# A change to a kernel

A Trainium2 kernel in Tile for eight cores. Each change is traced through the code before it is run; then its result is given, and at the end why.

## The inputs

From the reference program:

~~~python
kernel_name = 'mk_vit_tower_cls_d1_tok_img1024_r4_56a1a1'
~~~

The reference program's inputs, by name, type and shape, before any split over the cores:

~~~text
x: bfloat16 [8, 256, 64, 2]
cls_tok: bfloat16 [1, 1, 256]
L0_tok_log_dt: bfloat16 [256]
L0_tok_inv_A_real: bfloat16 [256, 64]
L0_tok_A_imag: bfloat16 [256, 64]
L0_tok_B_ri: bfloat16 [256, 64, 2]
L0_attn_in_proj_w: bfloat16 [1024, 256]
L0_attn_conv_w: bfloat16 [512, 1, 4]
L0_attn_conv_b: bfloat16 [512]
L0_attn_x_proj_w: bfloat16 [33, 512]
L0_attn_dt_proj_w: bfloat16 [512, 1]
L0_attn_dt_proj_b: bfloat16 [512]
L0_attn_A_log: bfloat16 [512, 16]
L0_attn_D: bfloat16 [512]
L0_attn_out_proj_w: bfloat16 [256, 512]
L0_attn_ln_gamma: bfloat16 [256]
L0_attn_ln_beta: bfloat16 [256]
L0_ffn_w_g: bfloat16 [256, 8]
L0_ffn_c_fc: bfloat16 [8, 256, 1024]
L0_ffn_c_proj: bfloat16 [8, 1024, 256]
~~~

## The kernel

This version passes the check below. Parts that the changes do not touch are left out, as marked.

~~~python
from contextlib import ExitStack
import numpy as np
import ml_dtypes
import concourse.bass as bass
import concourse.tile as tile
from concourse import mybir
F32 = mybir.dt.float32
BF = mybir.dt.bfloat16
ALU = mybir.AluOpType
ACT = mybir.ActivationFunctionType
ALL = ("core_a", "core_b", "hbm")
GROUPS = [list(range(8))]
L = 257
CH = [(0, 65), (65, 129), (129, 193), (193, 257)]
# ... lines 15 to 25 left out
def _tables(nc):
# ... lines 27 to 37 left out
    return dict(
# ... lines 39 to 41 left out
        iota8=nc.inline_tensor(np.broadcast_to(np.arange(8, dtype=np.float32), (128, 8)).copy(), name="c_iota8"),
# ... lines 43 to 47 left out
def _body(tc, ins, outs):
    nc = tc.nc
    out = outs[0]
    V, S, G, T, D = nc.vector, nc.scalar, nc.gpsimd, nc.tensor, nc.sync
    tb = _tables(nc)
    with ExitStack() as es:
        cst = es.enter_context(tc.sbuf_pool(name="cst", bufs=1))
        wrk = es.enter_context(tc.sbuf_pool(name="wrk", bufs=2))
        wp = es.enter_context(tc.sbuf_pool(name="wp", bufs=1, side="right"))
        ps2 = es.enter_context(tc.psum_pool(name="ps2", bufs=2))
        ps1 = es.enter_context(tc.psum_pool(name="ps1", bufs=1))
        fp_ = tc.sbuf_pool(name="fp", bufs=1, side="right")
        fpool = fp_.__enter__()
        kp = tc.sbuf_pool(name="kp", bufs=1)
        kpool = kp.__enter__()
        def bank(tag):
            pool = ps1 if tag in ("py", "pz") else ps2
# ... lines 65 to 70 stand in the diff
        S.dma_start(out=xk[:], in_=ins["x"].rearrange("(j c) h n r -> (c h) j (n r)", j=2))
        D.dma_start(out=prm[:, 128:256], in_=ins["L0_tok_B_ri"][:, :, :].rearrange("h n r -> h (n r)"))
        def cw_(shape, dt, name):
# ... lines 74 to 80 stand in the diff
        D.dma_start(out=alog[:], in_=ins["L0_attn_A_log"][:, :].rearrange("(t p) n -> p t n", p=128))
        xpw = cw_([33, 512], BF, "xpw")
        D.dma_start(out=xpw[:], in_=ins["L0_attn_x_proj_w"][:, :])
        rows = cw_([1, 3, 512], BF, "rows")
        D.dma_start(out=rows[:, 0, :], in_=ins["L0_attn_conv_b"][:].rearrange("(o d) -> o d", o=1))
        D.dma_start(out=rows[:, 1, :], in_=ins["L0_attn_dt_proj_w"][:, :].rearrange("d o -> o d"))
        D.dma_start(out=rows[:, 2, :], in_=ins["L0_attn_dt_proj_b"][:].rearrange("(o d) -> o d", o=1))
        clsr = cw_([1, 256], BF, "clsr")
        D.dma_start(out=clsr[:], in_=ins["cls_tok"][0])
        wo = cw_([128, 2, 512], BF, "wo")
        D.dma_start(out=wo[:], in_=ins["L0_attn_out_proj_w"][:, :].rearrange("(t p) d -> p t d", p=128))
        dsk = cw_([128, 4], BF, "dsk")
        D.dma_start(out=dsk[:], in_=ins["L0_attn_D"][:].rearrange("(t p) -> p t", p=128))
        gbb = cst.tile([128, 2, 256], BF, name="gbb")
        D.dma_start(out=gbb[:, 0, :], in_=ins["L0_attn_ln_gamma"][:].rearrange("(o d) -> o d", o=1).to_broadcast([128, 256]))
        D.dma_start(out=gbb[:, 1, :], in_=ins["L0_attn_ln_beta"][:].rearrange("(o d) -> o d", o=1).to_broadcast([128, 256]))
        wgb = cw_([128, 2, 8], BF, "wgb")
        D.dma_start(out=wgb[:], in_=ins["L0_ffn_w_g"][:, :].rearrange("(t p) e -> p t e", p=128))
        sele = cst.tile([16, 8], BF, name="sele")
        D.dma_start(out=sele[:], in_=tb["sele"][:])
        s2 = cst.tile([16, 16], F32, name="s2")
        D.dma_start(out=s2[:], in_=tb["s2"][:])
        iota8 = cst.tile([128, 8], F32, name="iota8")
        D.dma_start(out=iota8[:], in_=tb["iota8"][:])
        pid = nc.sync.partition_id()
        rkm = cst.tile([16, 8], F32, name="rkm")
# ... lines 107 to 114 left out
        ones_f = kpool.tile([128, 128], F32, name="ones_f")
        G.memset(ones_f[:], 1.0)
        ident = cst.tile([128, 128], F32, name="ident")
        identb = cst.tile([128, 128], BF, name="identb")
        def diag(dst, src, n):
            G.affine_select(out=dst, in_=src.unsqueeze(2).to_broadcast([128, n, 128]),
                            pattern=[[0, n], [-1, 128]], compare_op=ALU.is_equal, fill=0.0,
                            base=0, channel_multiplier=1)
        diag(identb[:].unsqueeze(1), ones_f[:, 0:1], 1)
        diag(ident[:].unsqueeze(1), ones_f[:, 0:1], 1)
        eps = cst.tile([128, 1], F32, name="eps")
        G.memset(eps[:], 1e-5)
        onesr = cst.tile([1, L], BF, name="onesr")
        G.memset(onesr[:], 1.0)
# ... lines 129 to 143 stand in the diff
        cwh = kt([128, 16], "cwh")
        G.tensor_scalar_mul(cwh[:], cw[:].rearrange("p t k -> p (t k)"), 0.5)
        dconv = kt([128, 16, 128], "dconv", BF)
        for i in range(4):
            diag(dconv[:, 4 * i:4 * i + 4], cwh[:, 4 * i:4 * i + 4], 4)
        pq = bank("mm")
# ... lines 150 to 159 stand in the diff
        for hh in range(2):
            o = slice(64 * hh, 64 * hh + 64)
            for j in range(2):
# ... lines 163 to 170 stand in the diff
        zz = kt([128, 2, 16], "zz")
        V.tensor_mul(zz[:], z[:], z[:])
        sm = kt([128, 16], "sm")
        V.tensor_add(sm[:], zz[:, 0], zz[:, 1])
        den = kt([128, 16], "den")
        V.scalar_tensor_tensor(den[:], z[:, 0], -2.0, sm[:], ALU.mult, ALU.add)
        V.tensor_scalar_add(den[:], den[:], 1.0)
        rden = kt([128, 16], "rden")
        V.reciprocal(rden[:], den[:])
        V.tensor_scalar(sm[:], sm[:], -1.0, 1.0, ALU.mult, ALU.add)
        da = kt([128, 2, 16], "da")
# ... lines 182 to 188 stand in the diff
        S.mul(halfI[:], ident[:], 0.5)
        An = cst.tile([128, 4, NS], F32, name="An")
        S.activation(An[:], alog[:], ACT.Exp)
        dA_w = cst.tile([128, 4 * NS, 128], BF, name="dA_w")
        dD = cst.tile([128, 4, 128], BF, name="dD")
        def dA_diag(ts_):
            for t in ts_:
                diag(dA_w[:, t * NS:(t + 1) * NS], An[:, t], NS)
        hb = fpool.tile([1, 512], BF, name="hb")
        S.mul(hb[:], rows[:, 0, :], 0.5)
        dtb = fpool.tile([1, 512], BF, name="dtb")
# ... lines 200 to 239 stand in the diff
            def __init__(self, E, h0, nh, w):
                self.E, self.h0, self.nh = E, h0, nh
                self.Pl = kt([128, 2, nh, 33], "Pl" + w)
                self.Pr = kt([128, 2, nh, 64], "Pr" + w, F32R)
                self.t = kt([128, 2, 2, nh, 32], "t" + w)
                self.G01 = kt([128, 2, nh, 2, 8], "G01" + w)
                self.Gr = kt([128, 2, nh, 4, 8], "Gr" + w, F32R)
                self.t2 = kt([128, 2, 2, nh, 16], "t2" + w)
                self.hi = kt([128, 4, 2, nh], "hi" + w)
            def cmul(self, dst, src, m, n, conj=False, t=None):
                E, nh = self.E, self.nh
                t = self.t if t is None else t
                ta = t[:, 0, :, :, 0:n]
                tb_ = t[:, 1, :, :, 0:n]
                bc = lambda r: m[:, r].unsqueeze(2).unsqueeze(1).to_broadcast([128, 2, nh, n])
                E.tensor_tensor(ta, src, bc(0), ALU.mult)
                E.tensor_tensor(tb_, src, bc(1), ALU.mult)
                s0, s1 = (ALU.add, ALU.subtract) if conj else (ALU.subtract, ALU.add)
                E.tensor_tensor(dst(0), ta[:, 0], tb_[:, 1], s0)
                E.tensor_tensor(dst(1), ta[:, 1], tb_[:, 0], s1)
            def square(self, dst, src):
                E, nh = self.E, self.nh
                a, b = self.hi[:, 2], self.hi[:, 3]
                E.tensor_tensor(a, src, src[:, 0:1].to_broadcast([128, 2, nh]), ALU.mult)
                E.tensor_tensor(b[:, 0], src[:, 1], src[:, 1], ALU.mult)
                E.tensor_tensor(dst[:, 0], a[:, 0], b[:, 0], ALU.subtract)
                E.tensor_scalar_mul(dst[:, 1], a[:, 1], 2.0)
            def g0(self):
                hs_ = slice(self.h0, self.h0 + self.nh)
                self.cmul(lambda r: self.G01[:, r, :, 0, :], xs[:, :, hs_], B2[:, :, hs_], 8)
            def powers(self):
                E, P = self.E, self.Pl
                hs_ = slice(self.h0, self.h0 + self.nh)
# ... lines 273 to 280 left out
            def last(self):
                E, nh, P = self.E, self.nh, self.Pl
                t2 = self.t[:, :, :, :, 0:31]
                bc = lambda m, r, n: m[:, r].unsqueeze(2).unsqueeze(1).to_broadcast([128, 2, nh, n])
                E.tensor_tensor(t2[:, 0], P[:, :, :, 1:32], bc(P[:, :, :, 32], 0, 31), ALU.mult)
                self.square(self.hi[:, 0], P[:, :, :, 32])
                E.tensor_tensor(t2[:, 1], P[:, :, :, 1:32], bc(P[:, :, :, 32], 1, 31), ALU.mult)
                self.cmul(lambda r: self.G01[:, r, :, 1, :], self.G01[:, :, :, 0, :], self.hi[:, 0], 8, conj=True, t=self.t2)
                self.square(self.hi[:, 1], self.hi[:, 0])
                E.tensor_tensor(self.Pr[:, 0, :, 33:64], t2[:, 0, 0], t2[:, 1, 1], ALU.subtract)
# ... lines 291 to 298 stand in the diff
                    hp = self.h0 // 2 + j
                    if True:
                        o = slice(64 * hh, 64 * hh + 64)
                        for r in range(2):
                            T.matmul(pk[hh][:, 64 * hp:64 * hp + 64],
                                     lhsT=self.Pr[o, r, 2 * j:2 * j + 2, :].rearrange("p h b -> p (h b)"),
                                     rhs=self.Gr[o, r, 2 * j:2 * j + 2].rearrange("p h a c -> p (h a c)"),
                                     start=(r == 0), stop=(r == 1))
        cg = Chain(G, 12, 4, "g")
# ... lines 308 to 315 stand in the diff
            cv.mms(hh)
            cg.mms(hh)
        ks = kt([128, 32, 16], "ks")
        for hh in range(2):
            for q in range(2):
                o = slice(64 * q, 64 * q + 64)
                (V.tensor_copy if hh == 0 else S.copy)(
                    ks[o, :, 8 * hh:8 * hh + 8].rearrange("p ac h -> p h ac"),
                    pk[hh][o].rearrange("p (h q ac) -> p h q ac", h=8, q=2)[:, :, q])
        ptr = bank("mm")
        for a in range(4):
            T.transpose(ptr[:, 128 * a:128 * a + 128], ks[:, 8 * a:8 * a + 8].rearrange("p c h -> p (c h)"), ident[:])
        kts = kt([128, 2, 4, 64], "kts")
# ... lines 329 to 334 stand in the diff
            (recv,) = cc.sems
            inc = cc.remote_dma_broadcast_einops(
                kall[:].rearrange("p q d -> p (q d)"), kts[:].rearrange("p q a b -> p (q a b)"),
                remote_sem=recv, rearrange="R (S h) f -> S (R h) f", sizes={"S": 8})
# ... lines 339 to 360 stand in the diff
        for q in range(2):
            V.bn_stats(st6[:, q], kall[:, q])
            V.bn_aggr(mv[:, q], st6[:, q])
        rs = fpool.tile([128, 2], F32, name="rs")
        S.activation(rs[:], mv[:, :, 1], ACT.Ln, bias=eps[:])
        S.activation(rs[:], rs[:], ACT.Exp, scale=-0.5)
        S.preload_act_table_set("exp_and_others")
        for q in range(2):
            V.tensor_scalar(tok[:, q, 0], kall[:, q], mv[:, q, 0:1], rs[:, q:q + 1], ALU.subtract, ALU.mult)
        pxn = bank("mm")
        for q in range(2):
            for t in range(2):
                T.transpose(pxn[:, 256 * q + 128 * t:256 * q + 128 * t + 128],
                            tok[:, q, 0, 128 * t:128 * t + 128], ident[:])
        pxv_ = pxn[:].rearrange("p (q t k) -> p t k q", q=2, t=2)
        S.copy(xnb[:, :, 4:68].rearrange("p t (k q) -> p t k q", q=2), pxv_[:, :, 0:32])
        V.tensor_copy(xnb[:, :, 68:260].rearrange("p t (k q) -> p t k q", q=2), pxv_[:, :, 32:128])
        G.tensor_tensor(tok[:, :, 1], kall[:], gbb[:, 1:2, :].to_broadcast([128, 2, 256]), ALU.add)
        for c in range(4):
            for q in range(2):
                r0 = 1 if c == 0 else 0
                D.dma_start(out=tokq[r0 + q:r0 + q + 63:2, c], in_=tok[32 * c:32 * c + 32, q])
        kp.__exit__(None, None, None)
        sp_ = tc.sbuf_pool(name="sp", bufs=1, reuse_waits="tile")
        spool = sp_.__enter__()
        xc = cst.tile([128, 4, L], BF, name="xc")
        gz = cst.tile([128, 4, L], BF, name="gz")
        dt = cst.tile([128, 4, L], BF, name="dt")
        u = cst.tile([128, 4, L], BF, name="u")
        xd = cst.tile([32, L], BF, name="xd")
        def group_banks(n):
            k = 512 // n
            if k >= 4:
                b = bank("h1")
                return [(b[:, n * i:n * i + n]) for i in range(4)], [(0, 4, b[:, 0:4 * n].rearrange("p (t l) -> p t l", t=4))]
# ... lines 396 to 402 stand in the diff
                es_ = slice(128 * i, 128 * i + 128)
                T.matmul(blk[i], lhsT=hb[:, es_], rhs=onesr[:, 0:n], start=True, stop=False)
                for k in range(4):
                    for kk in range(2):
                        T.matmul(blk[i], lhsT=wc[:, kk, k, es_], rhs=xnb[:, kk, k + l0:k + l1],
                                 start=False, stop=(k == 3 and kk == 1))
# ... lines 409 to 431 stand in the diff
                S.activation(ab[:], g, ACT.Abs)
# ... lines 433 to 439 stand in the diff
                for (a, b, g, ab) in fin:
                    V.tensor_tensor(u[:, a:b, l0:l1], dt[:, a:b, l0:l1], xc[:, a:b, l0:l1], ALU.mult)
            return done
        def front_z(l0, l1):
            n = l1 - l0
            blk, grp = group_banks(n)
            for i in range(4):
                for kk in range(2):
                    T.matmul(blk[i], lhsT=wz[:, kk, 128 * i:128 * i + 128], rhs=xnb[:, kk, 3 + l0:3 + l1],
                             start=(kk == 0), stop=(kk == 1))
            fin = []
            for (a, b, g) in grp:
                th = fpool.tile([128, b - a, n], F32, name="thz", tag="thz", bufs=2)
                S.activation(th[:], g, ACT.Tanh)
                fin.append((gz[:, a:b, l0:l1], th[:], g))
            def done():
                for (o_, th, g) in fin:
                    V.scalar_tensor_tensor(o_, th, 1.0, g, ALU.add, ALU.mult)
            return done
# ... lines 459 to 465 left out
        def bc_store():
            D.dma_start(out=scr.rearrange("c r l -> r c l"), in_=xd[:, 65:257].rearrange("r (c l) -> r c l", c=3))
        def bc_load(c):
            for g in range(2):
                D.dma_start(out=bcs[c % 2][:, g, :, 2:66],
                            in_=scr[c - 1:c, 16 * g:16 * g + 16].to_broadcast([128, NS, 64]))
        def prep_bc0(g, ev):
            l0, l1 = CH[0]
            bc = bcs[0]
            for a in range(2):
                p_ = bank("sc")
                for k in range(8):
                    r_ = 16 * g + 8 * a + k
                    T.matmul(p_[:, 64 * k:64 * k + 64], lhsT=identb[0:32, r_:r_ + 1].to_broadcast([32, 128]),
                             rhs=xd[:, 1:65], start=True, stop=True)
                ev(bc[:, g, 8 * a:8 * a + 8, 2:66], p_[:].rearrange("p (n l) -> p n l", l=64))
            if g == 0:
                p_ = bank("mm")
                T.matmul(p_[:, 0:32], lhsT=xd[:, 0:1].to_broadcast([32, 128]), rhs=identb[0:32, 0:32],
                         start=True, stop=True)
                V.tensor_copy(bc[:, :, :, 1], p_[:, 0:32].rearrange("p (g n) -> p g n", g=2))
        def prep_dA(c, t):
            l0, l1 = CH[c]
            dA = dAs[(4 * c + t) % NB]
            for a in range(2):
                p_ = bank("sc")
                for k in range(8):
                    T.matmul(p_[:, 64 * k:64 * k + 64], lhsT=dA_w[:, t * NS + 8 * a + k, :],
                             rhs=dt[:, t, l1 - 64:l1], start=True, stop=True)
                S.activation(dA[:, 8 * a:8 * a + 8, 2:66], p_[:].rearrange("p (n l) -> p n l", l=64), ACT.Exp)
        def prep_dB(c, t, E=G):
            l0, l1 = CH[c]
            q0 = l1 - 64
            dB, bc = dBs[(4 * c + t) % NDB], bcs[c % 2]
            E.tensor_tensor(dB[:, :, 2:66], u[:, t, q0:l1].unsqueeze(1).to_broadcast([128, NS, 64]),
                            bc[:, 0, :, 2:66], ALU.mult)
            if c == 0:
                E.tensor_tensor(dB[:, :, 1:2], u[:, t, 0:1].unsqueeze(1).to_broadcast([128, NS, 1]),
                                bc[:, 0, :, 1:2], ALU.mult)
        def carry(c, t):
            if c:
                s_ = 4 * c + t
                G.tensor_copy(dBs[s_ % NDB][:, :, 1:2], hs[(s_ - 4) % 5][:, :, 65:66])
        chs = {}
        def scan(c, t):
            s_ = 4 * c + t
            flat = lambda x: x[:].rearrange("p a b -> p (a b)")
            h, bc = hs[s_ % 5], bcs[c % 2]
            V.tensor_tensor_scan(flat(h), flat(dAs[s_ % NB]), flat(dBs[s_ % NDB]), 0.0, ALU.mult, ALU.add)
        def cmulh(c, t):
            s_ = 4 * c + t
            h, bc = hs[s_ % 5], bcs[c % 2]
            chh = wrk.tile([128, NS, 66], BF, name="chh")
            V.tensor_tensor(chh[:, :, 2:66], h[:, :, 2:66], bc[:, 1, :, 2:66], ALU.mult)
            if c == 0:
                V.tensor_tensor(chh[:, :, 1:2], h[:, :, 1:2], bc[:, 1, :, 1:2], ALU.mult)
            chs[s_] = chh
        def reduce_n(c, t):
            l0, l1 = CH[c]
            n = l1 - l0
            if t == 0:
                pys[c] = bank("py")
            o_ = pys[c][:, n * t:n * t + n]
            chh = chs.pop(4 * c + t)
            T.matmul(o_, lhsT=dD[:, t, :], rhs=xc[:, t, l0:l1], start=True, stop=False)
            for k in range(NS):
                T.matmul(o_, lhsT=identb[:], rhs=chh[:, k, (1 if c == 0 else 2):66], start=False, stop=(k == NS - 1))
# ... lines 533 to 564 left out
        def tail2c(c):
# ... lines 566 to 570 left out
            p_ = bank("mm")
# ... lines 572 to 574 left out
        def tail3(c, ev):
# ... lines 576 to 582 left out
            for t in range(2):
                T.matmul(pl[0:n, 0:8], lhsT=x3T[:, t], rhs=wg[:, t], start=(t == 0), stop=(t == 1))
            st[c] = pl
        def tail3b(c, E):
            l0, l1 = CH[c]
# ... lines 588 to 593 left out
            E.tensor_tensor(dl[0:n], m8[0:n, 1:2], m8[0:n, 0:1], ALU.subtract)
# ... lines 595 to 597 left out
        def tail4(c, E):
            l0, l1 = CH[c]
            n = l1 - l0
            dl, i8f = st.pop(c)
            thr_ = wrk.tile([65, 1], F32, name="thr_")
            S.activation(thr_[0:n], dl[0:n], ACT.Tanh, scale=0.5)
            pp = wrk.tile([65, 2], F32, name="pp")
            E.tensor_scalar(pp[0:n, 0:1], thr_[0:n], -0.5, 0.5, ALU.mult, ALU.add)
            E.tensor_scalar(pp[0:n, 1:2], thr_[0:n], 0.5, 0.5, ALU.mult, ALU.add)
            mwt = wrk.tile([65, 2, 16], F32, name="mwt")
            for k in range(2):
                E.tensor_scalar(mwt[0:n, 0, 8 * k:8 * k + 8], iota8[0:n], i8f[0:n, k:k + 1], None, ALU.is_equal)
                E.tensor_scalar(mwt[0:n, 1, 8 * k:8 * k + 8], iota8[0:n], i8f[0:n, k:k + 1], pp[0:n, k:k + 1],
                                ALU.is_equal, ALU.mult)
            st[c] = mwt
        def tail5(c, ev):
            l0, l1 = CH[c]
            n = l1 - l0
            mwt = st.pop(c)
            pm = bank("mm")
            for k in range(2):
                T.transpose(pm[0:16, 66 * k:66 * k + n], mwt[0:n, k, :], ident[0:n, 0:n])
            ev(mw[:, :, l0:l1], pm[0:16, 0:132].rearrange("p (k l) -> p k l", k=2)[:, :, 0:n])
        def expert(c, e):
            l0, l1 = CH[c]
            n = l1 - l0
            g_ = wrk.tile([128, 8, n], BF, name="g_", tag="g_")
            fs = 8 if n * 8 <= 512 else 4
            for f0 in range(0, 8, fs):
                p_ = bank("h1")
                for f in range(fs):
                    for t in range(2):
                        T.matmul(p_[:, n * f:n * f + n], lhsT=fcw[e][:, t, 128 * (f0 + f):128 * (f0 + f) + 128],
                                 rhs=xt[:, t, l0:l1], start=(t == 0), stop=(t == 1))
# ... lines 632 to 638 stand in the diff
            if e % 2 == 0:
                pzs[c] = bank("pz")
            pz = pzs[c]
            for m in range(2):
                w = 2 * (e % 2) + m
# ... lines 644 to 649 stand in the diff
        def moe(c, es_):
            for e in es_:
                expert(c, e)
                if e > 0:
                    proj(c, e - 1)
# ... lines 655 to 660 stand in the diff
            G.memset(t_[:, :, 0:2], 0.0)
# ... lines 662 to 730 stand in the diff
            if c < 3:
# ... lines 732 to 770 stand in the diff
        zer = ep.tile([16, L], F32, name="zer")
        G.memset(zer[:], 0.0)
        cum = ep.tile([16, L], F32, name="cum")
        V.tensor_tensor_scan(cum[:], mw[:, 0, :], zer[:], 0.0, ALU.add, ALU.add)
        cnt = cst.tile([16, 1], F32, name="cnt")
        V.tensor_copy(cnt[:], cum[:, L - 1:L])
        call = cst.tile([16, 8, 1], F32, name="call")
        with tc.collective(replica_groups=GROUPS, shared_outs=[call[:]], sems=1) as cc:
# ... lines 779 to 785 stand in the diff
        T.matmul(po[0:16, 0:8], lhsT=ident[0:16, 0:16], rhs=cm[:], start=True, stop=False)
        T.matmul(po[0:16, 0:8], lhsT=s2[:], rhs=call[:].rearrange("p r o -> p (r o)"), start=False, stop=True)
        off = cst.tile([16, 1], F32, name="off")
        V.tensor_reduce(off[:], po[0:16, 0:8], mybir.AxisListType.X, ALU.add)
        thr = cst.tile([16, 1], F32, name="thr")
        V.tensor_scalar(thr[:], off[:], -1.0, CAP, ALU.mult, ALU.add)
        wk = cst.tile([16, L], BF, name="wk")
        V.scalar_tensor_tensor(wk[:], cum[:], thr[:], mw[:, 1, :], ALU.is_le, ALU.mult)
        def weights(c):
            l0, l1 = CH[c]
            n = l1 - l0
            wbc = ep.tile([128, 8, 66], BF, name="wbc", tag="wbc", bufs=2)
            for a in range(2):
                pw = bank("sc")
                for e in range(4):
                    T.matmul(pw[:, n * e:n * e + n], lhsT=sele[:, 4 * a + e:4 * a + e + 1].to_broadcast([16, 128]),
# ... lines 802 to 820 stand in the diff
                inc = cc.remote_dma_broadcast_einops(fa[:], fo[:], remote_sem=recv, repeat="R p f -> S p R f")
# ... lines 822 to 828 stand in the diff
~~~

## The check

Each version is built for the chip and then run in the instruction-level simulator with its race detector on. The run must end, and the outputs must be finite and agree with the reference within bounds. A version can fail by a data race, a semaphore race, a deadlock, NaN or inf, wrong values, a read of memory that it has not written, or a refusal by the build. The simulator fills memory that was never written with NaN and refuses most reads of bytes that still belong to an earlier tile. Tile gives a tile its slot at its first write; tiles of one tag take their slots in the order in which the code first writes them, while other ready work may be reordered; a deadlock over slots is found when the kernel is built.

## Change 1, to the kernel above

~~~diff
--- before.py
+++ after.py
@@ -65,6 +65,7 @@
             return pool.tile([128, 512], F32, name=tag, tag=tag)
         prm = kpool.tile([32, 257], BF, name="prm")
         xk = kpool.tile([128, 2, 128], BF, name="xk")
+        S.preload_act_table_set("exp_and_others")
         D.dma_start(out=prm[:, 256:257], in_=ins["L0_tok_log_dt"][:].rearrange("(h o) -> h o", o=1))
         D.dma_start(out=prm[:, 0:64], in_=ins["L0_tok_inv_A_real"][:, :])
         S.dma_start(out=prm[:, 64:128], in_=ins["L0_tok_A_imag"][:, :])
@@ -74,7 +75,6 @@
             return kpool.tile(shape, dt, name=name)
         cw = cw_([128, 4, 4], BF, "cw")
         S.dma_start(out=cw[:], in_=ins["L0_attn_conv_w"][:, :, :].rearrange("(t p) o k -> p t (o k)", p=128))
-        S.preload_act_table_set("exp_and_others")
         wi = cw_([128, 8, 256], BF, "wi")
         D.dma_start(out=wi[:], in_=ins["L0_attn_in_proj_w"][:, :].rearrange("(t p) d -> p t d", p=128))
         alog = cw_([128, 4, NS], BF, "alog")
@@ -129,15 +129,15 @@
         def newton(var, p, k, pool, tag, E=None):
             E = E or V
             t_ = pool.tile([128, 4], F32, name="nw" + tag, tag="nw" + tag)
-            ve, y, a = t_[0:p, 0:1], t_[0:p, 1:2], t_[0:p, 2:3]
+            ve, y, a, hv = (t_[0:p, i:i + 1] for i in range(4))
             I32 = mybir.dt.int32
             V.tensor_scalar_add(ve, var, 1e-5)
             V.tensor_scalar(y.bitcast(I32), ve.bitcast(I32), 1, None, ALU.logical_shift_right)
+            E.tensor_scalar(hv, ve, -0.5, None, ALU.mult)
             E.tensor_scalar(y.bitcast(I32), y.bitcast(I32), -1.0, float(0x5F3759DF), ALU.mult, ALU.add)
             for _ in range(2):
-                E.tensor_scalar(a, ve, y, y, ALU.mult, ALU.mult)
-                E.tensor_scalar(a, a, -0.5, 1.5, ALU.mult, ALU.add)
-                E.tensor_tensor(y, y, a, ALU.mult)
+                E.tensor_scalar(a, hv, y, y, ALU.mult, ALU.mult)
+                E.tensor_scalar(y, a, 1.5, y, ALU.add, ALU.mult)
             return y
         def kt(shape, name, dt=F32):
             return kpool.tile(shape, dt, name=name)
@@ -150,10 +150,17 @@
         pqv = pq[:, 0:80].rearrange("p (q h) -> p q h", q=5)
         srcs = [prm[:, 256:257].to_broadcast([32, 64]), prm[:, 0:64], prm[:, 64:128], prm[:, 128:256:2],
                 prm[:, 129:256:2]]
-        for q, s_ in enumerate(srcs):
-            for hh in range(2):
-                o = slice(64 * hh, 64 * hh + 64)
-                T.matmul(pqv[o, q, :], lhsT=s_, rhs=identb[0:32, 16 * hh:16 * hh + 16], start=True, stop=True)
+        pq2 = bank("sc")
+        pqw = pq2[:, 0:32].rearrange("p (q h) -> p q h", q=2)
+        def params(qs, dst):
+            for i, q in enumerate(qs):
+                for hh in range(2):
+                    o = slice(64 * hh, 64 * hh + 64)
+                    T.matmul(dst[o, i, :], lhsT=srcs[q], rhs=identb[0:32, 16 * hh:16 * hh + 16], start=True, stop=True)
+        params(range(3), pqv)
+        et = kt([128, 2, 16], "et")
+        S.activation(et[:], pqv[:, 0:2], ACT.Exp)
+        params(range(3, 5), pqw)
         px = bank("mm")
         pxv = px[:, 0:256].rearrange("p (r h c) -> p r h c", r=2, h=16)
         idv = identb[:].rearrange("p (c q h) -> p q h c", c=4, q=2)
@@ -163,8 +170,6 @@
                 for r in range(2):
                     T.matmul(pxv[o, r, :, 4 * j:4 * j + 4], lhsT=xk[:, j, r::2], rhs=idv[:, hh],
                              start=True, stop=True)
-        et = kt([128, 2, 16], "et")
-        S.activation(et[:], pqv[:, 0:2], ACT.Exp)
         z = kt([128, 2, 16], "z")
         V.scalar_tensor_tensor(z[:, 0], et[:, 1], -0.5, et[:, 0], ALU.mult, ALU.mult)
         V.scalar_tensor_tensor(z[:, 1], pqv[:, 2], 0.5, et[:, 0], ALU.mult, ALU.mult)
@@ -182,7 +187,7 @@
         V.tensor_mul(da[:, 0], sm[:], rden[:])
         V.scalar_tensor_tensor(da[:, 1], z[:, 1], -2.0, rden[:], ALU.mult, ALU.mult)
         B2 = kt([128, 2, 16], "B2")
-        S.mul(B2[:], pqv[:, 3:5], 2.0)
+        S.mul(B2[:], pqw, 2.0)
         xs = kt([128, 2, 16, 8], "xs")
         S.copy(xs[:], pxv[:])
         halfI = kt([128, 128], "halfI", BF)
@@ -200,40 +205,6 @@
         S.copy(dtb[:], rows[:, 2, :])
         wg = cst.tile([128, 2, 8], F32, name="wg")
         S.copy(wg[:], wgb[:])
-        wc = fpool.tile([128, 2, 4, 512], BF, name="wc")
-        wz = fpool.tile([128, 2, 512], BF, name="wz")
-        for et_ in range(4):
-            for kk in range(2):
-                p_ = bank("h1")
-                T.matmul(p_[:], lhsT=wi[:, et_, 128 * kk:128 * kk + 128],
-                         rhs=dconv[:, 4 * et_:4 * et_ + 4, :], start=True, stop=True)
-                S.copy(wc[:, kk, :, 128 * et_:128 * et_ + 128], p_[:].rearrange("p (k e) -> p k e", k=4))
-        xpT = cst.tile([128, 4, 32], BF, name="xpT")
-        p_ = bank("h1")
-        for t in range(4):
-            T.matmul(p_[:, 32 * t:32 * t + 32], lhsT=xpw[:, 128 * t:128 * t + 128],
-                     rhs=identb[0:33, 1:33], start=True, stop=True)
-        S.copy(xpT[:], p_[:, 0:128].rearrange("p (t m) -> p t m", t=4))
-        cmp_ = fpool.tile([128, 4, 512], BF, name="cmp_")
-        for t in range(4):
-            p_ = bank("h1")
-            T.matmul(p_[:], lhsT=xpw[0:1, 128 * t:128 * t + 128], rhs=rows[:, 1, :], start=True, stop=True)
-            S.copy(cmp_[:, t, :], p_[:])
-        for kk in range(2):
-            p_ = bank("h1")
-            for et_ in range(4):
-                T.matmul(p_[:, 128 * et_:128 * et_ + 128], lhsT=wi[:, 4 + et_, 128 * kk:128 * kk + 128],
-                         rhs=halfI[:], start=True, stop=True)
-            S.copy(wz[:, kk, :], p_[:])
-        woT = cst.tile([128, 4, 256], BF, name="woT")
-        for j in range(2):
-            p_ = bank("h1")
-            for t in range(2):
-                for m in range(2):
-                    T.matmul(p_[:, 256 * t + 128 * m:256 * t + 128 * m + 128],
-                             lhsT=wo[:, m, 128 * (2 * j + t):128 * (2 * j + t) + 128], rhs=identb[:],
-                             start=True, stop=True)
-            S.copy(woT[:, 2 * j:2 * j + 2, :], p_[:].rearrange("p (t m) -> p t m", t=2))
         pk = [bank("sc"), bank("sc")]
         F32R = mybir.dt.float32r
         class Chain:
@@ -291,8 +262,9 @@
                 E.tensor_tensor(self.Pr[:, 1, :, 33:64], t2[:, 0, 1], t2[:, 1, 0], ALU.add)
                 self.cmul(lambda r: self.Gr[:, r, :, 2:4, :].rearrange("p h a c -> p h (a c)"),
                           self.G01[:].rearrange("p r h a c -> p r h (a c)"), self.hi[:, 1], 16, conj=True, t=self.t2)
-            def round(self):
+            def round_p(self):
                 S.copy(self.Pr[:, :, :, 0:33], self.Pl[:])
+            def round_g(self):
                 S.copy(self.Gr[:, :, :, 0:2, :], self.G01[:])
             def mms(self, hh):
                 for j in range(self.nh // 2):
@@ -308,8 +280,55 @@
         cv = Chain(V, 0, 12, "v")
         for ch in (cg, cv):
             ch.powers()
+        wc = fpool.tile([128, 2, 4, 512], BF, name="wc")
+        wz = fpool.tile([128, 2, 512], BF, name="wz")
+        for et_ in range(4):
+            for kk in range(2):
+                p_ = bank("h1")
+                T.matmul(p_[:], lhsT=wi[:, et_, 128 * kk:128 * kk + 128],
+                         rhs=dconv[:, 4 * et_:4 * et_ + 4, :], start=True, stop=True)
+                S.copy(wc[:, kk, :, 128 * et_:128 * et_ + 128], p_[:].rearrange("p (k e) -> p k e", k=4))
+        for ch in (cg, cv):
+            ch.round_p()
+        xpT = cst.tile([128, 4, 32], BF, name="xpT")
+        p_ = bank("h1")
+        for t in range(4):
+            T.matmul(p_[:, 32 * t:32 * t + 32], lhsT=xpw[:, 128 * t:128 * t + 128],
+                     rhs=identb[0:33, 1:33], start=True, stop=True)
+        S.copy(xpT[:], p_[:, 0:128].rearrange("p (t m) -> p t m", t=4))
+        cmp_ = fpool.tile([128, 4, 512], BF, name="cmp_")
+        for t in range(4):
+            p_ = bank("h1")
+            T.matmul(p_[:], lhsT=xpw[0:1, 128 * t:128 * t + 128], rhs=rows[:, 1, :], start=True, stop=True)
+            S.copy(cmp_[:, t, :], p_[:])
+        for ch in (cg, cv):
             ch.last()
-            ch.round()
+        for ch in (cg, cv):
+            ch.round_g()
+        warm = ps1.tile([128, 512], F32, name="warm", tag="pz")
+        def keep_warm(k, rhs=None):
+            for _ in range(k):
+                if rhs is None:
+                    T.matmul(warm[:], lhsT=identb[:], rhs=dconv[:, 0:4, :], start=True, stop=True)
+                else:
+                    T.matmul(warm[:, 0:256], lhsT=ident[:], rhs=rhs, start=True, stop=True)
+        keep_warm(5)
+        tokq = cst.tile([65, 4, 2, 256], F32, name="tokq")
+        xnb = fpool.tile([128, 2, L + 3], BF, name="xnb")
+        G.memset(xnb[:, :, 0:3], 0.0)
+        cst6 = kt([1, 6], "cst6")
+        cmv = kt([1, 2], "cmv")
+        V.bn_stats(cst6[:], clsr[:])
+        V.bn_aggr(cmv[:], cst6[:])
+        crs = newton(cmv[:, 1:2], 1, 1, kpool, "c")
+        V.tensor_scalar(tokq[0:1, 0, 0], clsr[:], cmv[:, 0:1], crs, ALU.subtract, ALU.mult)
+        G.tensor_tensor(tokq[0:1, 0, 1], clsr[:], gbb[0:1, 1, :], ALU.add)
+        xclsb = kt([1, 256], "xclsb", BF)
+        V.tensor_copy(xclsb[:], tokq[0:1, 0, 0])
+        p_ = bank("h1")
+        for t in range(2):
+            T.matmul(p_[:, t:t + 1], lhsT=xclsb[:, 128 * t:128 * t + 128], rhs=onesr[:, 0:1], start=True, stop=True)
+        S.copy(xnb[:, :, 3], p_[:, 0:2])
         G.tensor_scalar_mul(An[:], An[:], -1.0)
         dA_diag(range(2))
         for hh in range(2):
@@ -329,6 +348,21 @@
         for q in range(2):
             (V.tensor_copy if q == 0 else S.copy)(
                 kts[:, q], ptr[:].rearrange("p (a q b) -> p q a b", a=4, q=2)[:, q])
+        for kk in range(2):
+            p_ = bank("h1")
+            for et_ in range(4):
+                T.matmul(p_[:, 128 * et_:128 * et_ + 128], lhsT=wi[:, 4 + et_, 128 * kk:128 * kk + 128],
+                         rhs=halfI[:], start=True, stop=True)
+            S.copy(wz[:, kk, :], p_[:])
+        woT = cst.tile([128, 4, 256], BF, name="woT")
+        for j in range(2):
+            p_ = bank("h1")
+            for t in range(2):
+                for m in range(2):
+                    T.matmul(p_[:, 256 * t + 128 * m:256 * t + 128 * m + 128],
+                             lhsT=wo[:, m, 128 * (2 * j + t):128 * (2 * j + t) + 128], rhs=identb[:],
+                             start=True, stop=True)
+            S.copy(woT[:, 2 * j:2 * j + 2, :], p_[:].rearrange("p (t m) -> p t m", t=2))
         S.preload_act_table_set("natural_log_exp_and_others")
         kall = fpool.tile([128, 2, 256], F32, name="kall")
         with tc.collective(replica_groups=GROUPS, shared_outs=[kall[:]], sems=1) as cc:
@@ -339,22 +373,7 @@
             cc.wait_inc(recv, inc, acquire=[kall[:]])
         dA_diag(range(2, 4))
         diag(dD[:], dsk[:], 4)
-        tokq = cst.tile([65, 4, 2, 256], F32, name="tokq")
-        xnb = fpool.tile([128, 2, L + 3], BF, name="xnb")
-        G.memset(xnb[:, :, 0:3], 0.0)
-        cst6 = kt([1, 6], "cst6")
-        cmv = kt([1, 2], "cmv")
-        V.bn_stats(cst6[:], clsr[:])
-        V.bn_aggr(cmv[:], cst6[:])
-        crs = newton(cmv[:, 1:2], 1, 1, kpool, "c")
-        V.tensor_scalar(tokq[0:1, 0, 0], clsr[:], cmv[:, 0:1], crs, ALU.subtract, ALU.mult)
-        G.tensor_tensor(tokq[0:1, 0, 1], clsr[:], gbb[0:1, 1, :], ALU.add)
-        xclsb = kt([1, 256], "xclsb", BF)
-        V.tensor_copy(xclsb[:], tokq[0:1, 0, 0])
-        p_ = bank("h1")
-        for t in range(2):
-            T.matmul(p_[:, t:t + 1], lhsT=xclsb[:, 128 * t:128 * t + 128], rhs=onesr[:, 0:1], start=True, stop=True)
-        S.copy(xnb[:, :, 3], p_[:, 0:2])
+        keep_warm(3, kall[:, 0])
         tok = fpool.tile([128, 2, 2, 256], F32, name="tok")
         st6 = fpool.tile([128, 2, 6], F32, name="st6")
         mv = fpool.tile([128, 2, 2], F32, name="mv")
@@ -396,7 +415,7 @@
             b = [bank("h1"), bank("h1")]
             return ([b[i // 2][:, n * (i % 2):n * (i % 2) + n] for i in range(4)],
                     [(2 * j, 2 * j + 2, b[j][:, 0:2 * n].rearrange("p (t l) -> p t l", t=2)) for j in range(2)])
-        def front_xc(l0, l1):
+        def front_xc(l0, l1, tanh=True):
             n = l1 - l0
             blk, grp = group_banks(n)
             for i in range(4):
@@ -409,23 +428,35 @@
             fin = []
             for (a, b, g) in grp:
                 th = fpool.tile([128, b - a, n], F32, name="th", tag="th", bufs=2)
-                S.activation(th[:], g, ACT.Tanh)
+                if tanh:
+                    S.activation(th[:], g, ACT.Tanh)
+                else:
+                    S.activation(th[:], g, ACT.Exp, scale=-2.0)
+                    S.activation(th[:], th[:], ACT.Ln, bias=1.0)
+                    S.activation(th[:], th[:], ACT.Exp, scale=-1.0)
                 fin.append((xc[:, a:b, l0:l1], th[:], g))
             def done():
                 for (o_, th, g) in fin:
-                    V.scalar_tensor_tensor(o_, th, 1.0, g, ALU.add, ALU.mult)
+                    if tanh:
+                        V.scalar_tensor_tensor(o_, th, 1.0, g, ALU.add, ALU.mult)
+                    else:
+                        V.scalar_tensor_tensor(o_, th, 2.0, g, ALU.mult, ALU.mult)
             return done
         def front_dt(l0, l1):
             n = l1 - l0
+            def xd_():
+                p_ = bank("mm")
+                for t in range(4):
+                    T.matmul(p_[0:32, 0:n], lhsT=xpT[:, t], rhs=xc[:, t, l0:l1], start=(t == 0), stop=(t == 3))
+                S.copy(xd[:, l0:l1], p_[0:32, 0:n])
+            if l0:
+                xd_()
             blk, grp = group_banks(n)
             for i in range(4):
                 ts_ = slice(128 * i, 128 * i + 128)
                 T.matmul(blk[i], lhsT=dtb[:, ts_], rhs=onesr[:, 0:n], start=True, stop=False)
                 for k in range(4):
                     T.matmul(blk[i], lhsT=cmp_[:, k, ts_], rhs=xc[:, k, l0:l1], start=False, stop=(k == 3))
-            p_ = bank("mm")
-            for t in range(4):
-                T.matmul(p_[0:32, 0:n], lhsT=xpT[:, t], rhs=xc[:, t, l0:l1], start=(t == 0), stop=(t == 3))
             fin = []
             for (a, b, g) in grp:
                 ab = fpool.tile([128, b - a, n], F32, name="ab", tag="th", bufs=2)
@@ -433,7 +464,8 @@
                 S.activation(ab[:], ab[:], ACT.Exp, scale=-1.0)
                 S.activation(ab[:], ab[:], ACT.Ln, bias=1.0)
                 fin.append((a, b, g, ab))
-            S.copy(xd[:, l0:l1], p_[0:32, 0:n])
+            if l0 == 0:
+                xd_()
             def done():
                 for (a, b, g, ab) in fin:
                     V.scalar_tensor_tensor(dt[:, a:b, l0:l1], g, 0.0, ab[:], ALU.max, ALU.add)
@@ -632,7 +664,7 @@
                 S.activation(g_[:, f0:f0 + fs], p_[:, 0:fs * n].rearrange("p (f l) -> p f l", l=n), ACT.Gelu)
             gs[(c, e)] = g_
         gs, pzs = {}, {}
-        def proj(c, e):
+        def proj(c, e, store=True):
             l0, l1 = CH[c]
             n = l1 - l0
             g_ = gs.pop((c, e))
@@ -644,6 +676,8 @@
                 for f in range(8):
                     T.matmul(pz[:, n * w:n * w + n], lhsT=pjw[e][:, f, 128 * m:128 * m + 128], rhs=g_[:, f],
                              start=(f == 0), stop=(f == 7))
+            if e % 2 == 1 and not store:
+                return pz
             if e % 2 == 1:
                 S.copy(Y[:, e - 1:e + 1, :, c, 0:n].rearrange("p e m l -> p (e m) l"),
                        pz[:, 0:4 * n].rearrange("p (w l) -> p w l", w=4))
@@ -655,6 +689,7 @@
                 if e == 7:
                     proj(c, 7)
         xc0 = front_xc(0, 65)
+        keep_warm(3)
         xc0()
         S.preload_act_table_set("natural_log_exp_and_others")
         for t_ in dAs:
@@ -662,69 +697,76 @@
         for t_ in dBs:
             G.memset(t_[:, :, 0:2], 0.0)
         dt0 = front_dt(0, 65)
+        keep_warm(5)
         dt0()
         prep_bc0(0, V.tensor_copy)
         prep_dA(0, 0)
         prep_dB(0, 0, V)
         prep_bc0(1, S.copy)
-        for t in range(1, 4):
+        for t in range(1, 3):
             prep_dA(0, t)
             prep_dB(0, t)
-        S.preload_act_table_set("exp_and_others")
+        xc1 = front_xc(65, 257, tanh=False)
+        prep_dA(0, 3)
+        prep_dB(0, 3)
         scan(0, 0)
         cmulh(0, 0)
-        xc1 = front_xc(65, 257)
         reduce_n(0, 0)
         scan(0, 1)
+        cmulh(0, 1)
         xc1()
-        cmulh(0, 1)
-        z0 = front_z(0, 65)
-        z1 = front_z(65, 257)
-        S.preload_act_table_set("natural_log_exp_and_others")
         reduce_n(0, 1)
-        scan(0, 2)
-        z0()
-        cmulh(0, 2)
-        z1()
         dt1 = front_dt(65, 257)
         bc_store()
+        bc_load(1)
+        scan(0, 2)
+        cmulh(0, 2)
         reduce_n(0, 2)
+        dt1()
         scan(0, 3)
-        dt1()
-        bc_load(1)
+        cmulh(0, 3)
         for e in range(2, 5):
             load_expert(e)
         bc_load(2)
         for e in range(5, 8):
             load_expert(e)
-        fp_.__exit__(None, None, None)
-        tp = es.enter_context(tc.sbuf_pool(name="tp", bufs=1, side="right", reuse_waits="tile"))
-        h2t = tp.tile([65, 4, 256], F32, name="h2t")
-        xt = tp.tile([128, 2, L], BF, name="xt")
-        mw = tp.tile([16, 2, L], F32, name="mw")
-        Y = tp.tile([128, 8, 2, 4, 66], BF, name="Y")
-        cmulh(0, 3)
         for t in range(4):
             prep_dA(1, t)
             carry(1, t)
             prep_dB(1, t)
-        reduce_n(0, 3)
+            if t == 0:
+                z0 = front_z(0, 65)
+                reduce_n(0, 3)
+        S.preload_act_table_set("gelu_and_others")
+        z1 = front_z(65, 257)
         for c in range(1, 4):
             p = c - 1
             scan(c, 0)
+            if c == 1:
+                z0()
             tail1(p)
             cmulh(c, 0)
+            if c == 1:
+                z1()
+                fp_.__exit__(None, None, None)
+                tp = es.enter_context(tc.sbuf_pool(name="tp", bufs=1, side="right", reuse_waits="tile"))
+                h2t = tp.tile([65, 4, 256], F32, name="h2t")
+                xt = tp.tile([128, 2, L], BF, name="xt")
+                mw = tp.tile([16, 2, L], F32, name="mw")
+                Y = tp.tile([128, 8, 2, 4, 66], BF, name="Y")
+            reduce_n(c, 0)
             if p > 0:
                 moe(p - 1, range(2, 4))
                 tail5(p - 1, S.copy)
-            reduce_n(c, 0)
             tail2a(p, G)
             scan(c, 1)
             tail2b(p, G)
             cmulh(c, 1)
             if p > 0:
-                moe(p - 1, range(4, 8))
+                moe(p - 1, range(4, 6))
             reduce_n(c, 1)
+            if p > 0:
+                moe(p - 1, range(6, 8))
             scan(c, 2)
             tail2c(p)
             cmulh(c, 2)
@@ -732,39 +774,41 @@
                 prep_dA(c + 1, 0)
                 prep_dA(c + 1, 1)
             tail3(p, S.copy)
+            reduce_n(c, 2)
             if c < 3:
                 prep_dA(c + 1, 2)
                 prep_dA(c + 1, 3)
-            reduce_n(c, 2)
-            if c < 3:
                 for t in range(3):
                     carry(c + 1, t)
                     prep_dB(c + 1, t)
             scan(c, 3)
+            cmulh(c, 3)
             tail3b(p, G)
-            cmulh(c, 3)
             if c < 3:
                 carry(c + 1, 3)
                 prep_dB(c + 1, 3)
                 if c == 1:
                     bc_load(3)
-            moe(p, range(0, 2))
-            tail4(p, G)
-            reduce_n(c, 3)
-        moe(2, range(2, 3))
+                moe(p, range(0, 1))
+                reduce_n(c, 3)
+                tail4(p, G)
+                moe(p, range(1, 2))
+            else:
+                moe(p, range(0, 2))
+                reduce_n(c, 3)
+                tail4(p, G)
+                moe(p, range(2, 3))
         tail1(3)
+        moe(2, range(3, 5))
         tail5(2, S.copy)
-        moe(2, range(3, 4))
         tail2a(3, V)
         tail2b(3, V)
-        moe(2, range(4, 6))
         tail2c(3)
-        moe(2, range(6, 7))
+        moe(2, range(5, 8))
         tail3(3, V.tensor_copy)
-        moe(2, range(7, 8))
         tail3b(3, V)
         tail4(3, V)
-        moe(3, range(0, 1))
+        moe(3, range(0, 2))
         tail5(3, V.tensor_copy)
         sp_.__exit__(None, None, None)
         ep = es.enter_context(tc.sbuf_pool(name="ep", bufs=1, reuse_waits="tile"))
@@ -779,7 +823,7 @@
             (recv,) = cc.sems
             inc = cc.remote_dma_broadcast_einops(call[:], cnt[:], remote_sem=recv, repeat="R p f -> S p R f")
             cc.wait_inc(recv, inc, acquire=[call[:]])
-        moe(3, range(1, 4))
+        moe(3, range(2, 4))
         cm = cst.tile([16, 8], F32, name="cm")
         V.tensor_tensor(cm[:], call[:].rearrange("p r o -> p (r o)"), rkm[:], ALU.mult)
         po = bank("mm")
@@ -802,19 +846,36 @@
                              rhs=wk[:, l0:l1], start=True, stop=True)
                 V.tensor_copy(wbc[:, 4 * a:4 * a + 4, 0:n], pw[:, 0:4 * n].rearrange("p (e l) -> p e l", l=n))
             return wbc
-        def combine(c, wbc):
-            l0, l1 = CH[c]
-            n = l1 - l0
-            yw = ep.tile([128, 8, 2, n], BF, name="yw", tag="yw", bufs=2)
+        pfs = {}
+        def accum(c, yw, e0, ne):
+            l0, l1 = CH[c]
+            n = l1 - l0
+            if e0 == 0:
+                pfs[c] = bank("mm")
             for m in range(2):
-                V.tensor_tensor(yw[:, :, m, :], Y[:, :, m, c, 0:n], wbc[:, :, 0:n], ALU.mult)
-            pf = bank("mm")
+                for e in range(ne):
+                    T.matmul(pfs[c][0:n, 128 * m:128 * m + 128], lhsT=yw[:, e, m, :], rhs=identb[:],
+                             start=(e0 + e == 0 and m == 0), stop=(e0 + e == 7), skip_group_check=True)
+        def combine(c, wbc, e0=0, ne=8):
+            l0, l1 = CH[c]
+            n = l1 - l0
+            yw = ep.tile([128, ne, 2, n], BF, name="yw", tag="yw", bufs=2)
             for m in range(2):
-                ms = slice(128 * m, 128 * m + 128)
-                for e in range(8):
-                    T.matmul(pf[0:n, ms], lhsT=yw[:, e, m, :], rhs=identb[:], start=(e == 0), stop=(e == 7))
+                V.tensor_tensor(yw[:, :, m, :], Y[:, e0:e0 + ne, m, c, 0:n], wbc[:, e0:e0 + ne, 0:n], ALU.mult)
+            accum(c, yw, e0, ne)
+        def proj_w(c, e, wbc):
+            l0, l1 = CH[c]
+            n = l1 - l0
+            pz = proj(c, e, store=False)
+            yw = ep.tile([128, 2, 2, n], BF, name="yw2", tag="yw2", bufs=2)
+            V.tensor_tensor(yw[:], pz[:, 0:4 * n].rearrange("p (e m l) -> p e m l", e=2, m=2),
+                            wbc[:, e - 1:e + 1, 0:n].unsqueeze(2).to_broadcast([128, 2, 2, n]), ALU.mult)
+            accum(c, yw, e - 1, 2)
+        def send(c):
+            l0, l1 = CH[c]
+            n = l1 - l0
             fo = ep.tile([n, 256], BF, name=f"fo{c}")
-            V.tensor_tensor(fo[:], pf[0:n, 0:256], h2t[0:n, c], ALU.add)
+            V.tensor_tensor(fo[:], pfs[c][0:n, 0:256], h2t[0:n, c], ALU.add)
             fa = ep.tile([n, 8, 256], BF, name=f"fa{c}")
             with tc.collective(replica_groups=GROUPS, shared_outs=[fa[:]], sems=1) as cc:
                 (recv,) = cc.sems
@@ -822,7 +883,21 @@
                 cc.wait_inc(recv, inc, acquire=[fa[:]])
             D.dma_start(out=out[:, l0:l1, :].rearrange("b t d -> t b d"), in_=fa[:])
         combine(0, weights(0))
+        expert(3, 4)
+        proj(3, 3)
         combine(1, weights(1))
-        moe(3, range(4, 8))
-        combine(2, weights(2))
-        combine(3, weights(3))
+        send(0)
+        expert(3, 5)
+        send(1)
+        w3 = weights(3)
+        combine(3, w3, 0, 4)
+        proj(3, 4)
+        expert(3, 6)
+        proj_w(3, 5, w3)
+        w2 = weights(2)
+        expert(3, 7)
+        proj(3, 6)
+        proj_w(3, 7, w3)
+        send(3)
+        combine(2, w2)
+        send(2)
~~~

### Trace

1. Hunks in order.
   - `preload_act_table_set` moves up.
   - `newton` gains column `hv`.
   - `params` splits `pq` over `pq2` (tag "sc"); `et` moves and `B2` reads `pqw`.
   - `wc`, `xpT` and `cmp_` move after `powers`; `wz` and `woT` move after `kts`. `round` is split.
   - `warm` (tag "pz") and `keep_warm` are new. The class-token block moves up.
   - `front_xc` gains an Exp/Ln form, and `xd_` is placed by `l0`.
   - `proj` gains `store`. The scan schedule and the `fp`/`tp` swap move.
   - The tail gets `accum`, `combine`, `proj_w` and `send`, using `pfs` (tag "mm"), `yw` and `yw2`.

2. `newton`: `hv = -0.5*ve`, `a = hv*y*y`, then `y = (a+1.5)*y`, which equals the old `y*(1.5-0.5*ve*y*y)`. `t_` has four columns and `range(4)` names them all. The last instruction has one immediate and one `[P,1]` fp32 pointer; no dtype mismatch arises. `y` is output and scalar of a one-element row, so no later element can read an overwritten value.

3. `params`: `pqv` slots 0 to 2 take sources 0 to 2; `pqw` slots 0 and 1 take 3 and 4. `et` reads 0 and 1, `z` reads 2, and `B2` reads `pqw`. Tag "sc" runs `pq2`, `pk[0]`, `pk[1]` over two slots; `pk[1]` needs `S.mul(B2[:], pqw, 2.0)` finished, and that instruction needs nothing from `pk`. No cycle.

4. Moved weights: `wi`, `halfI`, `wo`, `xpw` and `rows` are all read before `kp.__exit__`. `round_p` follows `powers`, which makes `Pl`; `round_g` follows `last`, which completes the chain. `last` writes `Pr` columns 33:64 while `round_p` writes 0:33, so their order does not affect values. The class-token block finds `newton`, `kt`, `gbb`, `clsr` and `onesr` already defined.

5. `keep_warm` reads `identb` (pool `cst`) and `dconv[:, 0:4, :]`, 512 columns into one bank. `dconv` comes from `kt`, hence from `kpool`. The first call and the `kall` call stand before `kp.__exit__(None, None, None)`, but `keep_warm(3)` and `keep_warm(5)` stand after it. Can `sp` tiles take those bytes first?
   - The memsets of `dAs` and `dBs` stand between the two calls, and their allocation lines are left out.
   - A tile's release depends on all its accessors, and slots are given when the schedule is formed. On that rule both late calls hold `dconv`, and a tile over its bytes waits for them.
   - Does that wait close a ring? Before `keep_warm(5)` come `front_xc` and `front_dt`, which use `xc`, `xd` (both `cst`), `xnb`, `cmp_`, `th` (all `fp`) and PSUM. None is a `dAs` or `dBs` tile. The memsets can wait while those matmuls run.
   - If the release were instead fixed at the exit, the second call could read bytes already given to another tile. The printed lines do not show that; the risk stays open.

6. `warm` holds the single "pz" slot until `keep_warm(5)`. The next "pz" request is in `proj`, during the loop from c=2. `warm` is only written, each time with `start=True`, so nothing depends on its numbers.

7. `front_xc(..., tanh=False)`: exp(-2g), then ln(1+that), then exp(-that) gives sigmoid(2g). `done` forms 2·sigmoid(2g)·g, which equals (tanh g + 1)·g. For 192 columns it takes both "h1" banks and both "th" slots. `xc1()` comes before `front_dt(65, 257)`, so `ab` and the next banks find them free. Between, `prep_dA` uses "sc" and `reduce_n` uses "py".

8. `front_dt` at l0=65 runs `xd_` first on "mm", writing `xd[:, 65:257]` before `bc_store`. `bc_load(1)` writes `bcs[1]`. `bc_load(2)` writes `bcs[0]` after `cmulh(0, 3)`, the last traced reader of that buffer; `bc_load(3)` follows `cmulh(1, 3)`.

9. `z0` and `z1`: `z0` takes one "h1" bank and one "thz" slot, `z1` wants two of each. The second waits for `z0()`, written after `scan(1, 0)`. That scan's inputs (`prep_dA(1,0)`, `carry`, `prep_dB`) all stand earlier and need neither `z1` bank. So the wait ends. `z0()` precedes `tail1(0)`, and `z1()` precedes `fp_.__exit__`, so `wz`, `xnb` and `thz` are read before their pool closes. The body of `tail1` is left out, so whether it names a `tp` tile cannot be read here.

10. Scan loop: `chh` has two buffers. `cmulh(0,3)` is followed by `reduce_n(0,3)` before `cmulh(1,0)`. In each pass one product is pending at a time. The "py" bank of chunk c is first written in `reduce_n(c,0)`, after `tail1(p)`. Experts: c=1 does 0, 1 of chunk 0; c=2 does 2..3, 4..5, 6..7; c=3 ends with chunk 2 at 0, 1, 2, then 3..4 and 5..7 follow. None is missed, and `tail5(2)` follows `tail4(2)`.

11. Tail experts of chunk 3: `moe` issues experts 0 to 3 with proj 0 to 2. Then come expert 4, proj 3, expert 5, proj 4, expert 6, proj 5, expert 7, proj 6, proj 7. At most two `g_` tiles live. `proj(3, 4)` opens "pz" only after the copy of pair 2, 3 frees it; `proj(3, 6)` only after the multiply in `proj_w(3, 5)`.

12. `proj_w`: columns are w = 2(e%2)+m, matching "(e m l)". `wbc[:, 4:6, 0:64]` broadcasts to [128,2,2,64]. VectorE has one PSUM input and one SBUF input, and writes bf16 to SBUF; legal.

13. `accum`: only e=0, m=0 has `start`. The Trainium skill's PSUM page says that clears the whole bank's bits on the written quadrants, so the first m=1 matmul finds clear bits in columns 128 to 255 and overwrites; the rest add. Chunk 3 opens with experts 0 to 3 and later adds 4..5 and 6..7 without another start. For n=65 three quadrants are both cleared and written.

14. "mm" order: `po`, `pfs[0]`, `pfs[1]`, `pfs[3]`, `pfs[2]`. `send(0)` and `send(1)` precede `combine(3, w3, 0, 4)`, so two slots suffice. `wbc` over two slots runs w0, w1, w3, w2; w3 stays live while w2 takes w1's slot, after `combine(1)` read it. `yw` with ne=4 fits the larger slot; `yw2` at 512 bytes a buffer is small.

15. The riskiest new access is `dconv` in the two late `keep_warm` calls. The release's dependence on all accessors closes it, with no ring through `dAs`, and `warm` is never read. If that closure fails, a read of another tile's bytes comes first. Accumulation, slots and values otherwise hold. The forecast is a pass, with that reservation.

Verdict before the run: it passes the check (chance of passing: 62 in 100).

### Result

The version passed the check.

## Why change 1 passed

A near version produced NaN or inf:

~~~text
concourse.bass_interp.WorkerFailure: Worker process crashed during simulation: 1 (exit code 1), 2 (exit code 1), 3 (exit code 1), 5 (exit code 1), 6 (exit code 1), 8 (exit code 1)
Worker 1 raised bass_rust.NonfiniteError: kall_514 has 123 nan elements, 0.18768310546875%
(The other workers' errors are in this exception's `raised`, and on stderr.)
~~~

From that version to this one:

~~~diff
--- before.py
+++ after.py
@@ -309,5 +309,8 @@
         def keep_warm(k, rhs=None):
             for _ in range(k):
-                T.matmul(warm[:], lhsT=identb[:], rhs=dconv[:, 0:4, :] if rhs is None else rhs, start=True, stop=True)
+                if rhs is None:
+                    T.matmul(warm[:], lhsT=identb[:], rhs=dconv[:, 0:4, :], start=True, stop=True)
+                else:
+                    T.matmul(warm[:, 0:256], lhsT=ident[:], rhs=rhs, start=True, stop=True)
         keep_warm(5)
         tokq = cst.tile([65, 4, 2, 256], F32, name="tokq")
@@ -371,5 +374,5 @@
         dA_diag(range(2, 4))
         diag(dD[:], dsk[:], 4)
-        keep_warm(6, kall[:, 0].bitcast(BF))
+        keep_warm(3, kall[:, 0])
         tok = fpool.tile([128, 2, 2, 256], F32, name="tok")
         st6 = fpool.tile([128, 2, 6], F32, name="st6")
~~~

The place most easily broken is the operand of the second warm-up: `keep_warm(3, kall[:, 0])`. The code feeds 256 fp32 values per partition as they are, with fp32 `ident` as the other operand, into `warm[:, 0:256]`, so the matmul sees only the finite fp32 values received.

The near version passed `kall[:, 0].bitcast(BF)`. Each fp32 word then becomes two bf16 numbers, and the lower 16 bits are mantissa bits that can spell any exponent, all ones included. The message says 123 elements of `kall_514` are NaN, 0.18768310546875%: that is 123 of 65536, or 128 partitions × 512 bf16 elements. If the low halves are evenly spread, about 1 in 256 of the 32768 has an all-ones exponent, about 128. The count fits. The whole of `kall` read as fp32 also has 128 × 2 × 256 = 65536 elements, so the total alone does not name the view; the repair does, since it reads the same words as fp32 and passes.

The rule comes from the message: the simulator rejects nonfinite operands of a plain matmul such as this one, even though `warm` is read by nothing printed. On a chip the garbage would likely stay in `warm`; not run.

Arrival is covered too: `cc.wait_inc(recv, inc, acquire=[kall[:]])` makes this core's later reads of `kall` wait for the pushes.

The trace in hindsight. The pass was forecast without examining the point the near version broke: no step looks at the dtype of `kall[:, 0]`, its pairing with `ident`, or the wait before its read. Step 5 mentions the `kall` call only for its place before the pool closes.

Step 6 is false where it says the next "pz" request is "during the loop from c=2". At c=1, `moe(p, range(1, 2))` runs `expert(0, 1)` and then `proj(0, 0)`, which requests "pz". Its closure survives, since both late `keep_warm` calls come earlier.

Step 5's doubt about late reads of `dconv`, resting on left-out allocations and a release assumption, is settled for this simulator run. Steps 9 and 10 lean on the left-out `tail1`; that schedule also built and ran.

To carry over. When a dummy matmul is added to keep the array busy, check what its operand bits mean in the dtype it reads: an fp32 buffer bitcast to bf16 can contain NaN patterns, which this simulator rejects even when nothing reads the product.
